# A change to a kernel

A Trainium2 kernel in raw Bass. Each change is traced through the code before it is run; then its result is given, and at the end why.

## The inputs

The reference program's inputs, by name, type and shape:

~~~text
L0_attn_x: float32 [16, 512, 256]
L0_attn_Wq: float32 [512, 256]
L0_attn_Wkv_down: float32 [64, 256]
L0_attn_Wk_up: float32 [512, 64]
L0_attn_Wv_up: float32 [512, 64]
L0_attn_Wo: float32 [256, 512]
L0_ffn_w_gate: float32 [704, 256]
L0_ffn_w_up: float32 [704, 256]
L0_ffn_w_down: float32 [256, 704]
~~~

## The kernel

This version passes the check below. Parts that the changes do not touch are left out, as marked.

~~~python
from contextlib import ExitStack
import concourse.bass as bass
from concourse import mybir
ALU = mybir.AluOpType
ACT = mybir.ActivationFunctionType
AX = mybir.AxisListType
F32 = mybir.dt.float32
F32R = mybir.dt.float32r
U32 = mybir.dt.uint32
BF16 = mybir.dt.bfloat16
P = 128
BLOCK = 16
EXPONENT = 0x7F800000
MAGIC = 1.5 * 2.0 ** 22
MAGIC_SQUARE = (2.0 ** 22 / 6) ** 0.5
MAGIC_LEAST = 2.0 ** 24 / 3
LEAST_SCALE = 1e-12
SHRINK = 1.0 + 2.0 ** -22
LN_EPS = 1e-5
SCALE_STEPS = 4
ROUND_STEPS = 3
class At:
    def __init__(self, c, k=0, i=None):
        self.c, self.k, self.i = c, k, i
    def plus(self, d):
        return At(self.c + d, self.k, self.i)
    def over(self, n):
        return At(self.c // n, self.k // n, self.i)
    def times(self, n, d=0):
        return At(self.c * n + d, self.k * n, self.i)
    def value(self):
        return self.c if self.i is None else self.i * self.k + self.c
    def n(self, per=1, add=0):
        return self.times(per, add).value()
    def any(self, per=1, add=0):
        return self.i is not None or self.c * per + add > 0
    def within(self, n):
        return self.i is not None or 0 <= self.c < n
def transformer_layer(nc, x, Wq, Wkv_down, Wk_up, Wv_up, Wo, w_gate, w_up, w_down, out):
    B, T, D = x.shape
    R = Wkv_down.shape[0]
    HD = Wq.shape[0]
    DH = 64
    H = HD // DH
    I = w_gate.shape[0]
    PAIRS = H // 2
    QH = 4
    QR = P // 4
    CH = T // P
    KD = D // P
    HALF = I // 2
    IB = [(a, min(P, HALF - a)) for a in range(0, HALF, P)]
    NB = len(IB)
    SLOTS = B * H
    assert R == DH == 64 and H == 2 * CH and T == 512 and KD == 2 and HALF % BLOCK == 0 and NB == 3
    assert B % 2 == 0 and B >= 6
    with ExitStack() as ctx:
        def sb(name, shape, dt=F32):
            return ctx.enter_context(nc.sbuf_tensor(name, shape, dt))
        def sem(name):
            return ctx.enter_context(nc.semaphore(name))
        x_in = sb("x_in", [P, 2, CH, D])
        acc = sb("acc", [P, 2, CH, D])
        xn = sb("xn", [P, 2, D])
        xq = sb("xq", [P, 2, D])
        xt_hi = sb("xt_hi", [P, 2, 2 * KD, T], F32R)
        xt_lo = sb("xt_lo", [P, 2, 2 * KD, T], F32R)
        lat = sb("lat", [P, 2, T], F32R)
# ... lines 69 to 74 left out
        with nc.sbuf_tensor("weights_in", [P, 3 * CH * T], F32) as stage:
# ... lines 76 to 88 left out
        x_norm = sb("x_norm", [P, D])
        w_magic = sb("w_magic", [P, 2, HALF], BF16)
        h_magic = sb("h_magic", [P, HALF], BF16)
        x_magic = sb("x_magic", [P, D], BF16)
        NBH, NBX = HALF // BLOCK, D // BLOCK
        h_small = sb("h_small", [P, 2, 4, NBH])
        x_small = sb("x_small", [P, 2, 4, NBX])
# ... lines 96 to 109 left out
        stats = sb("stats", [P, 2, 6])
        mean_var = sb("mean_var", [P, 2, 2])
        rstd = sb("rstd", [P, 2, 2])
        shift = sb("shift", [P, 2, 2])
        minus_half = sb("minus_half", [P, 1])
        MROW = HALF - (NB - 1) * P
        assert MROW % 32 == 0 and MROW + CH <= P
        aflat = acc[:, :, :, :].rearrange("p a b c -> p (a b c)")
        NR = -(-I // P)
# ... lines 119 to 131 left out
        inv_rows = nc.dram_tensor("inv_rows", (2, 4, T // 2), F32).ap()
        def psum(name):
            return ctx.enter_context(nc.psum_tensor(name, [P, 512], F32))
        mx = [psum("mx0"), psum("mx1")]
        st = [psum("st0"), psum("st1")]
        po = psum("po")
        m0, m1, m2 = psum("m0"), psum("m1"), psum("m2")
        x_loaded = [[sem(f"x_loaded{b}{c}") for c in range(CH)] for b in range(2)]
        w_loaded = sem("w_loaded")
# ... lines 141 to 153 left out
        w_lo_done = sem("w_lo_done")
        x_scales = sem("x_scales")
        x_norm_done = sem("x_norm_done")
        x_square = sem("x_square")
        x_magic_done = sem("x_magic_done")
        x_round = sem("x_round")
        x_grid = sem("x_grid")
        xq_done = sem("xq_done")
        stats_step = sem("stats_step")
        var_done = sem("var_done")
        rstd_step = sem("rstd_step")
        shift_step = sem("shift_step")
        xn_done = sem("xn_done")
        xt_psum = sem("xt_psum")
        xt_hi_done = sem("xt_hi_done")
        xt_lo_done = sem("xt_lo_done")
        lat_psum = sem("lat_psum")
        lat_hi_done = sem("lat_hi_done")
        lat_lo_done = sem("lat_lo_done")
        ltok_psum = sem("ltok_psum")
        ltok_part = sem("ltok_part")
        ltok_done = sem("ltok_done")
        q_psum = sem("q_psum")
        q_hi_done = sem("q_hi_done")
# ... lines 178 to 211 left out
        down_taken = sem("down_taken")
        res_loaded = [sem(f"res_loaded{c}") for c in range(CH)]
        wov_psum = sem("wov_psum")
        out_done = sem("out_done")
        out_stored = [[sem(f"out_stored{b}{j}") for j in range(2)] for b in range(2)]
        def next_chunk(t):
            n = t.plus(11).over(2)
            return n if t.c % 2 and n.within(B * CH) else None
        def norm_chunk(t):
            return next_chunk(t.plus(3))
        def q_pair(t):
            m = t.plus(3).over(2)
            return m if t.c % 2 and m.within(B * PAIRS) else None
        def lat_seq(t):
            s = t.over(H).plus(1)
            return s if t.c % H == 4 and s.within(B) else None
        def ltok_seq(t):
            s = t.over(H).plus(1)
            return s if t.c % H == 6 and s.within(B) else None
        def weighed_pair(t):
            m = t.plus(-2).over(2)
            return m if t.c % 2 == 0 and m.within(B * PAIRS) else None
        def scaled_pair(t):
            m = t.plus(-3).over(2)
            return m if t.c % 2 and m.within(B * PAIRS) else None
        def split_pair(t):
            return weighed_pair(t.plus(-2))
        def down_chunk(t):
            n = t.plus(-5).over(2)
            return n if t.c % 2 and n.within(B * CH) else None
        def wov_half(t):
            s = t.over(H).plus(-1)
            m = s.times(2, t.c % H - 2)
            return m if t.c % H in (2, 3) and m.within(B * 2) else None
        LEAD = [At(c) for c in range(-14, 0)]
        TAIL = [At(SLOTS + c) for c in range(6)]
        def lead_slots(slot):
            for t in LEAD:
                slot(t)
        def all_slots(eng, slot):
            for c in range(SLOTS):
                slot(At(c))
            for t in TAIL:
                slot(t)
        def early_jobs():
            yield ("lat", None, P, KD * P, wl_hi[:, :, :].rearrange("p k c -> p (k c)"),
                   wl_lo[:, :, :].rearrange("p k c -> p (k c)"), 1.0)
            for k in range(KD):
                yield ("qk", k, P, H * R, wqk_hi[:, k, :], wqk_lo[:, k, :], DH ** -0.5)
            for m in range(0, PAIRS, 2):
                yield ("wo_t", m, P, 2 * D, wo_t[:, m:m + 2, :].rearrange("p a d -> p (a d)"), None, 1.0)
            for m in range(0, PAIRS, 2):
                yield ("ov", m, P, 2 * D, wov_hi[:, m:m + 2, :].rearrange("p a d -> p (a d)"),
                       wov_lo[:, m:m + 2, :].rearrange("p a d -> p (a d)"), 1.0)
        def late_jobs():
            for w, off in ((gate_w, 0), (up_w, I)):
                for n in range(0, NR, 4):
                    for k in range(KD):
                        rows = min(4 * P, I - n * P)
                        a = off + n * P
                        yield ("gu", (w, k, n, rows), P, rows, wgu_hi[:, k, a:a + rows], wgu_lo[:, k, a:a + rows], 1.0)
            for j in range(2):
                for n, (a, w) in enumerate(IB):
                    yield ("down", (j * HALF + a, w), w, D, wd_hi[0:w, j, n, :], wd_lo[0:w, j, n, :], 0.5)
        spare = aflat[:, (NR + 1) * D:(NR + 1) * D + 8 * NBH].rearrange("p (r k b) -> p r k b", r=2, k=4)
        w_small = [h_small[:, 0, :, :], h_small[:, 1, :, :], spare[:, 0, :, :], spare[:, 1, :, :]]
        def w_set(n):
            return h_norm if n % 2 == 0 else on[:, :]
        EARLY = list(early_jobs())
        JOBS = EARLY + list(late_jobs())
        WBANKS = [st[0], st[1], po, m0]
        LOWS = [sum(job[5] is not None for job in JOBS[:n]) for n in range(len(JOBS) + 1)]
        def lead_work(t):
            i = t.c + 12
            if i < 0:
                return range(0), range(0)
            quants = (min(2 * i, len(WQUANT)), min(2 * i + 2, len(WQUANT)))
            last = [0] * 7 + [len(EARLY)] + [len(EARLY) + 8] * 2 + [len(JOBS)] * 2
            return range(*quants), range(last[i - 1] if i else 0, last[i])
        WQUANT = []
        for w in (gate_w, up_w):
# ... lines 293 to 297 left out
        def _(sp):
            def load_x(s, c):
                if s.c >= 2:
                    sp.wait_ge(xn_done, s.plus(-2).n(CH, c + 1))
                sp.dma_start(x_in[:, s.c % 2, c, :], x[s.value(), c * P:(c + 1) * P, :]).then_inc(x_loaded[s.c % 2][c], 16)
            load_x(At(0), 0)
            full = (I // P) * P
# ... lines 305 to 319 left out
            def place_query(m, u):
                h = 2 * m.c % QH + u
                sp.wait_ge(q_hi_done, m.n(1, 1))
                if u and m.over(2).any():
                    sp.wait_ge(st_psum, m.n(2 * CH, -2 * CH))
                for v in range(2):
                    sp.dma_start(q_hi[v * R:(v + 1) * R, h, :].bitcast(F32), qp_hi[u * R:(u + 1) * R, :].bitcast(F32)).then_inc(q_hi_placed[u], 16)
                sp.wait_ge(q_lo_done, m.n(1, 1))
                sp.dma_start(q_lo[0:R, h, :].bitcast(F32), qp_lo[u * R:(u + 1) * R, :].bitcast(F32)).then_inc(q_lo_placed[u], 16)
            def slot(t):
                m = scaled_pair(t)
                if m is not None:
                    sp.wait_ge(inv_done, m.n(1, 1))
                    sp.dma_start(inv_rows[m.c % 2], inv_den[0:P:QR, m.c % 2, :]).then_inc(inv_stored, 16)
                u = t.plus(1)
                if u.within(SLOTS):
                    sp.wait_ge(neg_done, u.n(1, 1))
                    sp.dma_start(q_lo[R:R + 1, u.c % QH, :].bitcast(F32), neg_max[MROW:MROW + CH, u.c % 2, :].bitcast(F32)).then_inc(neg_placed[u.c % 2], 16)
                if m is not None:
                    sp.wait_ge(inv_stored, m.n(16, 16))
                    for v in range(2):
                        sp.dma_start(inv_b[v * R:(v + 1) * R, :],
                                     inv_rows[m.c % 2, 2 * v:2 * v + 2, :].rearrange("k q -> (k q)").unsqueeze(0).broadcast_to([R, T])).then_inc(inv_spread, 16)
                m = wov_half(t.plus(-1))
                if m is not None:
                    s, j = m.over(2), m.c % 2
                    if t.i is None:
                        sp.wait_ge(out_done, m.n(1, 1))
                    sp.dma_start(out[s.value(), j * 2 * P:(j + 1) * 2 * P, :].rearrange("(c p) d -> p c d", p=P),
                                 acc[:, s.c % 2, 2 * j:2 * j + 2, :]).then_inc(out_stored[s.c % 2][j], 16)
                m = q_pair(t)
                if m is not None:
                    place_query(m, 0)
                d = t.over(2)
                if t.c % 2 == 0 and d.within(B * CH):
                    s, c = d.over(CH), d.c % CH
                    if d.c == 0:
                        sp.wait_ge(w_psum, len(JOBS))
                        sp.wait_ge(wq_done, len(WQUANT))
                    if s.c >= 2:
                        sp.wait_ge(out_stored[s.c % 2][c // 2], s.over(2).n(16))
                    sp.dma_start(acc[:, s.c % 2, c, :], x[s.value(), c * P:(c + 1) * P, :]).then_inc(res_loaded[c], 16)
                n = t.plus(19).over(2)
                if t.c % 2 and CH <= n.c < B * CH:
                    load_x(n.over(CH), n.c % CH)
                if m is not None:
                    place_query(m, 1)
# ... lines 367 to 372 left out
        def _(pool):
# ... lines 374 to 379 left out
            def blocks(ap):
                return ap.rearrange("p (b e) -> p b e", e=BLOCK)
            def times_blocks(dst, src, per_block):
                rows, cols = src.shape
                return pool.tensor_tensor(blocks(dst), blocks(src),
                                          per_block.unsqueeze(2).broadcast_to([rows, cols // BLOCK, BLOCK]), ALU.mult)
            def weight_norm(q):
                w, rows, cols = WQUANT[q]
                if q >= 2:
                    pool.wait_ge(wq_done, q - 1)
                pool.wait_ge(w_scales, SCALE_STEPS * (q + 1))
                times_blocks(w_set(q)[0:rows, 0:cols], w[0:rows, :], w_small[q % 4][0:rows, 3, 0:cols // BLOCK]).then_inc(w_norm_done, 1)
            def weights(t, half):
                for q in lead_work(t)[0][half:half + 1]:
                    w, rows, cols = WQUANT[q]
                    if q == 0:
                        weight_norm(0)
                    if q + 1 < len(WQUANT):
                        weight_norm(q + 1)
                    ratio = w_set(q)[0:rows, 0:cols]
                    pool.wait_ge(w_round, q + 1)
                    pool.tensor_tensor(ratio, ratio, w_magic[0:rows, q % 2, 0:cols], ALU.subtract).then_inc(w_grid, 1)
                    pool.wait_ge(w_grid, q + 1)
                    times_blocks(w[0:rows, :], ratio, w_small[q % 4][0:rows, 1, 0:cols // BLOCK]).then_inc(wq_done, 1)
            def add_keys(t, kc):
                total, last = key_sum[:, t.c % 2, :], probs[:, t.c % 2, kc, :]
                pool.wait_ge(exp_done, t.n(CH, kc + 1))
                if kc == 1:
                    if t.over(2).any():
                        pool.wait_ge(den_psum, t.over(2).n())
                    first = probs[:, t.c % 2, 0, :]
                else:
                    pool.wait_ge(sum_step, t.n(CH - 1, kc - 1))
                    first = total
                pool.tensor_tensor(total, first, last, ALU.add).then_inc(sum_step, 1)
            def slot(t):
                w = t.plus(-1)
                if w.within(SLOTS):
                    add_keys(w, 3)
                m = split_pair(t)
                if m is not None:
                    pool.wait_ge(on_hi_done, m.n(1, 1))
                    pool.tensor_tensor(on_lo[:, m.c % PAIRS, :], on[:, :], on_hi[:, m.c % PAIRS, :].bitcast(F32),
                                       ALU.subtract).then_inc(on_lo_done, 1)
                if w.within(SLOTS):
                    pool.wait_ge(h_magic_done, w.n(1, 1))
                    pool.wait_ge(turned, w.n(1, 2))
                    pool.tensor_tensor(h_norm[:, :], h_norm[:, :], h_magic[:, :], ALU.add).then_inc(h_round, 1)
                    pool.wait_ge(h_round, w.n(1, 1))
                    pool.tensor_tensor(h_norm[:, :], h_norm[:, :], h_magic[:, :], ALU.subtract).then_inc(h_grid, 1)
                    pool.wait_ge(h_grid, w.n(1, 1))
                    times_blocks(hq[:, w.c % 2, 0:HALF], h_norm[:, :], h_small[:, w.c % 2, 1, :]).then_inc(hq_done, 1)
                n = norm_chunk(w)
                if n is not None:
                    pool.wait_ge(x_magic_done, n.n(1, 1))
                    if n.any(1, -1):
                        pool.wait_ge(xt_psum, n.n(1, -1))
                    pool.tensor_tensor(x_norm[:, :], x_norm[:, :], x_magic[:, :], ALU.add).then_inc(x_round, 1)
                    pool.wait_ge(x_round, n.n(1, 1))
                    pool.tensor_tensor(x_norm[:, :], x_norm[:, :], x_magic[:, :], ALU.subtract).then_inc(x_grid, 1)
                    pool.wait_ge(x_grid, n.n(1, 1))
                    times_blocks(xq[:, n.c % 2, :], x_norm[:, :], x_small[:, n.c % 2, 1, :]).then_inc(xq_done, 1)
                n = norm_chunk(t)
                if n is not None:
                    pool.wait_ge(var_done, n.n(1, 1))
                    pool.tensor_tensor(rstd[:, n.c % 2, 1:2], rstd[:, n.c % 2, 0:1], minus_half[:, :],
                                       ALU.pow).then_inc(rstd_step, 1)
                if t.i is None and t.c < 0:
                    weights(t, 0)
                if t.within(SLOTS):
                    if t.any():
                        pool.wait_ge(hq_done, t.n())
                    pool.wait_ge(h_scales, t.n(SCALE_STEPS, SCALE_STEPS))
                    times_blocks(h_norm[:, :], hid[:, t.c % 2, :], h_small[:, t.c % 2, 3, :]).then_inc(h_norm_done, 1)
                if n is not None:
                    if n.any():
                        pool.wait_ge(xq_done, n.n())
                    pool.wait_ge(x_scales, n.n(SCALE_STEPS, SCALE_STEPS))
                    times_blocks(x_norm[:, :], xn[:, n.c % 2, :], x_small[:, n.c % 2, 3, :]).then_inc(x_norm_done, 1)
                if t.i is None and t.c < 0:
                    weights(t, 1)
                if t.within(SLOTS):
                    add_keys(t, 1)
                    add_keys(t, 2)
# ... lines 464 to 466 left out
        def _(act):
            def jobs(numbers):
                for n in numbers:
                    _, _, rows, cols, hi, _, factor = JOBS[n]
                    act.wait_ge(w_psum, n + 1)
                    act.activation(hi, WBANKS[n % 4][0:rows, 0:cols], ACT.Copy, scale=factor).then_inc(w_hi_done, 1)
            def weights(t, half):
                for q in lead_work(t)[0][half:half + 1]:
                    w, rows, cols = WQUANT[q]
                    square = hid[0:rows, q % 2, 0:cols]
                    act.wait_ge(w_norm_done, q + 1)
                    act.activation(square, w_set(q)[0:rows, 0:cols], ACT.Square, scale=MAGIC_SQUARE).then_inc(w_square, 1)
                    act.wait_ge(w_square, q + 1)
                    if q >= 2:
                        act.wait_ge(w_grid, q - 1)
                    act.activation(w_magic[0:rows, q % 2, 0:cols], square, ACT.Copy, bias=MAGIC_LEAST).then_inc(w_magic_done, 1)
            def variance(t):
                n = norm_chunk(t)
                if n is not None:
                    b = n.c % 2
                    act.wait_ge(stats_step, n.n(2, 2))
                    if n.any(1, -1):
                        act.wait_ge(rstd_step, n.n(1, -1))
                    act.activation(rstd[:, b, 0:1], mean_var[:, b, 1:2], ACT.Copy, bias=LN_EPS).then_inc(var_done, 1)
                    act.activation(shift[:, b, 0:1], mean_var[:, b, 0:1], ACT.Copy, scale=-1.0).then_inc(shift_step, 1)
            def slot(t):
                def exp(kc):
                    if t.within(SLOTS):
                        act.wait_ge(st_psum, t.n(CH, kc + 1))
                        if t.over(2).any(CH, kc + 1 - CH):
                            act.wait_ge(pv_done, t.over(2).n(CH, kc + 1 - CH))
                        if kc == 0 and t.any(CH - 1, 1 - CH):
                            act.wait_ge(sum_step, t.n(CH - 1, 1 - CH))
                        act.activation(probs[:, t.c % 2, kc, :], st[kc % 2][:, :], ACT.Exp).then_inc(exp_done, 1)
                if t.within(SLOTS):
                    act.wait_ge(gate_psum, t.n(1, 1))
                    if t.any(1, -1):
                        act.wait_ge(h_norm_done, t.n(1, -1))
                    act.activation(hid[:, t.c % 2, :], m1[:, 0:HALF], ACT.Tanh, scale=0.5).then_inc(tanh_done, 1)
                u = t.plus(1)
                if u.within(SLOTS):
                    act.wait_ge(turned, u.n(1, 1))
                    if u.over(2).any(16):
                        act.wait_ge(neg_placed[u.c % 2], u.over(2).n(16))
                    act.activation(neg_max[MROW:MROW + CH, u.c % 2, :], m2[MROW:MROW + CH, (NB - 1) * P:NB * P], ACT.Copy, scale=-1.0).then_inc(neg_done, 1)
                u = t.plus(-2)
                if u.within(SLOTS):
                    act.wait_ge(turned, u.n(1, 4))
                    act.activation(ht_hi[:, u.c % 4, :, :], m2[:, 0:NB * P].rearrange("p (k q) -> p k q", k=NB),
                                   ACT.Copy).then_inc(ht_hi_done, 1)
                w = t.plus(-1)
                if w.within(SLOTS):
                    act.wait_ge(h_norm_done, w.n(1, 1))
                    act.activation(hid[:, w.c % 2, :], h_norm[:, :], ACT.Square, scale=MAGIC_SQUARE).then_inc(h_square, 1)
                    act.wait_ge(h_square, w.n(1, 1))
                    act.activation(h_magic[:, :], hid[:, w.c % 2, :], ACT.Copy, bias=MAGIC_LEAST).then_inc(h_magic_done, 1)
                n = norm_chunk(w)
                if n is not None:
                    act.wait_ge(x_norm_done, n.n(1, 1))
                    act.activation(xq[:, n.c % 2, :], x_norm[:, :], ACT.Square, scale=MAGIC_SQUARE).then_inc(x_square, 1)
                    act.wait_ge(x_square, n.n(1, 1))
                    act.activation(x_magic[:, :], xq[:, n.c % 2, :], ACT.Copy, bias=MAGIC_LEAST).then_inc(x_magic_done, 1)
                m = split_pair(t)
                if m is not None:
                    act.wait_ge(on_done, m.n(1, 1))
                    if m.over(PAIRS).any(2):
                        act.wait_ge(wov_psum, m.over(PAIRS).n(2))
                    act.activation(on_hi[:, m.c % PAIRS, :], on[:, :], ACT.Copy).then_inc(on_hi_done, 1)
                if t.c >= 0:
                    variance(t)
                exp(0)
                m = q_pair(t)
                if m is not None:
                    act.wait_ge(q_psum, m.n(1, 1))
                    if m.any(1, -1):
                        for u in range(2):
                            act.wait_ge(q_hi_placed[u], m.n(2 * 16))
                    act.activation(qp_hi[:, :], m1[:, :], ACT.Copy).then_inc(q_hi_done, 1)
                exp(1)
                exp(2)
                exp(3)
                s = lat_seq(t)
                if s is not None:
                    act.wait_ge(lat_psum, s.n(1, 1))
                    act.activation(lat[:, s.c % 2, :], m1[:, :], ACT.Copy).then_inc(lat_hi_done, 1)
                    act.activation(lat1[0:R, s.c % 2, :], m1[0:R, :], ACT.Copy).then_inc(lat_hi_done, 1)
                n = next_chunk(t)
                if n is not None:
                    c, b = n.c % CH, n.over(CH).c % 2
                    act.wait_ge(xt_psum, n.n(1, 1))
                    act.activation(xt_hi[:, b, :, c * P:(c + 1) * P], m2[:, :].rearrange("p (k q) -> p k q", k=2 * KD),
                                   ACT.Copy).then_inc(xt_hi_done, 1)
                s = ltok_seq(t)
                if s is not None:
                    act.wait_ge(ltok_psum, s.n(1, 1))
                    act.activation(lat_tok[:, s.c % 2, :, 0:R], m1[:, :].rearrange("p (c r) -> p c r", c=CH)[:, :, 0:R],
                                   ACT.Copy).then_inc(ltok_part, 1)
                n = norm_chunk(t)
                if n is not None:
                    s, c, b = n.over(CH), n.c % CH, n.c % 2
                    act.wait_ge(rstd_step, n.n(1, 1))
                    act.wait_ge(shift_step, n.n(2, 1))
                    act.activation(shift[:, b, 1:2], shift[:, b, 0:1], ACT.Copy, scale=rstd[:, b, 1:2]).then_inc(shift_step, 1)
                    act.wait_ge(shift_step, n.n(2, 2))
                    if n.any(1, -1):
                        act.wait_ge(xt_psum, n.n(1, -1))
                    act.activation(xn[:, b, :], x_in[:, s.c % 2, c, :], ACT.Identity, scale=rstd[:, b, 1:2],
                                   bias=shift[:, b, 1:2]).then_inc(xn_done, 1)
            for t in LEAD:
                jobs(lead_work(t)[1])
                variance(t)
                weights(t, 0)
                slot(t)
                weights(t, 1)
            all_slots(act, slot)
        @block.vector
        def _(dve):
            def scales(src, small, step, done, spare=None):
                rows, cols = src.shape
                b = src.rearrange("p (b e) -> p b e", e=BLOCK)
                least = 2 * LEAST_SCALE if step is h_scales else LEAST_SCALE
                largest, shrunk = (small[:, 0, :], small[:, 2, :]) if spare is None else (spare[:, 0, :], spare[:, 1, :])
                dve.tensor_reduce(largest, b, AX.X, ALU.max, apply_absolute_value=True).then_inc(step, 1)
                dve.wait_ge(step, done.n(SCALE_STEPS, 1))
                dve.tensor_scalar(shrunk, largest, SHRINK / 6.0, SHRINK * least, ALU.mult, ALU.max).then_inc(step, 1)
                dve.tensor_scalar(small[:, 1, :], largest, 1.0 / 6.0, least, ALU.mult, ALU.max).then_inc(step, 1)
                dve.wait_ge(step, done.n(SCALE_STEPS, 2))
                dve.reciprocal(small[:, 3, :], shrunk).then_inc(step, 1)
            def to_grid(a, e, step, done):
                dve.tensor_scalar(e.bitcast(U32), a.bitcast(U32), EXPONENT, None, ALU.bitwise_and).then_inc(step, 1)
                dve.wait_ge(step, done.n(ROUND_STEPS, 1))
                dve.tensor_scalar(e, e, 1.0, MAGIC, ALU.max, ALU.mult).then_inc(step, 1)
                dve.wait_ge(step, done.n(ROUND_STEPS, 2))
                dve.tensor_tensor(a, a, e, ALU.add).then_inc(step, 1)
            def jobs(numbers):
                for n in numbers:
                    _, _, rows, cols, hi, lo, factor = JOBS[n]
                    if lo is not None:
                        dve.wait_ge(w_hi_done, n + 1)
                        dve.scalar_tensor_tensor(lo, WBANKS[n % 4][0:rows, 0:cols], factor, hi.bitcast(F32),
                                                 ALU.mult, ALU.subtract).then_inc(w_lo_done, 1)
            def max_rows(t, qc):
                u = t.plus(2)
                if u.within(SLOTS):
                    dve.wait_ge(mx_psum, u.n(CH, qc + 1))
                    dve.tensor_reduce(hq[:, (u.c + 1) % 2, HALF + qc:HALF + qc + 1], mx[qc % 2][:, :], AX.X, ALU.max).then_inc(mx_taken, 1)
            def weight_scales(q):
                w, rows, cols = WQUANT[q]
                if q in (0, NR, 2 * NR):
                    dve.wait_ge(f_loaded[q // NR], 16 * (2 if q < 2 * NR else 1))
                if q >= 4:
                    dve.wait_ge(wq_done, q - 3)
                scales(w[0:rows, :], w_small[q % 4][0:rows, :, 0:cols // BLOCK], w_scales, At(q))
            def weights(t, half):
                for q in lead_work(t)[0][half:half + 1]:
                    w, rows, cols = WQUANT[q]
                    for a in range(q + 2 if q else 0, min(q + 3, len(WQUANT))):
                        weight_scales(a)
                    ratio = w_set(q)[0:rows, 0:cols]
                    dve.wait_ge(w_magic_done, q + 1)
                    dve.tensor_tensor(ratio, ratio, w_magic[0:rows, q % 2, 0:cols], ALU.add).then_inc(w_round, 1)
            def slot(t):
                n = norm_chunk(t)
                if n is not None:
                    s, c, b = n.over(CH), n.c % CH, n.c % 2
                    chunk = x_in[:, s.c % 2, c, :]
                    dve.wait_ge(x_loaded[s.c % 2][c], s.over(2).n(16, 16))
                    dve.bn_stats(stats[:, b, :], chunk).then_inc(stats_step, 1)
                    dve.wait_ge(stats_step, n.n(2, 1))
                    dve.bn_aggr(mean_var[:, b, :], stats[:, b, :]).then_inc(stats_step, 1)
                if t.i is None and t.c < 0:
                    weights(t, 0)
                max_rows(t, 0)
                max_rows(t, 1)
                if t.within(SLOTS):
                    h = hid[:, t.c % 2, :]
                    dve.wait_ge(tanh_done, t.n(1, 1))
                    dve.scalar_tensor_tensor(h, h, 1.0, m1[:, 0:HALF], ALU.add, ALU.mult).then_inc(silu_done, 1)
                if t.within(SLOTS):
                    dve.wait_ge(up_psum, t.n(1, 1))
                    dve.wait_ge(silu_done, t.n(1, 1))
                    dve.tensor_tensor(h, h, m0[:, 0:HALF], ALU.mult).then_inc(hid_done, 1)
                if t.within(SLOTS):
                    dve.wait_ge(hid_done, t.n(1, 1))
                    if t.any(1, -1):
                        dve.wait_ge(hq_done, t.n(1, -1))
                    scales(h, h_small[:, t.c % 2, :, :], h_scales, t,
                           m0[:, HALF:HALF + 2 * NBH].rearrange("p (k b) -> p k b", k=2))
                u = t.plus(-2)
# ... lines 656 to 660 left out
                if m is not None:
                    dve.wait_ge(q_hi_done, m.n(1, 1))
                    if m.any():
                        for u in range(2):
                            dve.wait_ge(q_lo_placed[u], m.n(16))
                    dve.tensor_tensor(qp_lo[:, :], m1[:, :], qp_hi[:, :].bitcast(F32), ALU.subtract).then_inc(q_lo_done, 1)
                m = weighed_pair(t)
                if m is not None:
                    dve.wait_ge(den_psum, m.n(1, 1))
                    if m.any(1, -1):
                        dve.wait_ge(inv_stored, m.n(16, -16))
                    dve.reciprocal(inv_den[:, m.c % 2, :], m2[:, 0:T // 2]).then_inc(inv_done, 1)
                d = down_chunk(t)
                if d is not None:
                    a = acc[:, d.over(CH).c % 2, d.c % CH, :]
                    dve.wait_ge(res_loaded[d.c % CH], d.over(CH).n(16, 16))
                    dve.wait_ge(down_psum, d.n(1, 1))
                    dve.tensor_tensor(a, m0[:, 0:D], a, ALU.add).then_inc(down_taken, 1)
                max_rows(t, 2)
                max_rows(t, 3)
                m = scaled_pair(t)
                if m is not None:
                    dve.wait_ge(inv_spread, m.n(32, 32))
                    dve.wait_ge(pv_done, m.n(CH, CH))
                    if m.any():
                        dve.wait_ge(on_hi_done, m.n())
                        dve.wait_ge(on_lo_done, m.n())
                    dve.tensor_tensor(on[:, :], po[:, :], inv_b[:, :], ALU.mult).then_inc(on_done, 1)
                s = ltok_seq(t)
                if s is not None:
                    whole = lat_tok[:, s.c % 2, :, 0:R]
                    dve.wait_ge(ltok_part, s.n(1, 1))
                    dve.tensor_tensor(whole, m1[:, :].rearrange("p (c r) -> p c r", c=CH)[:, :, R:P], whole,
                                      ALU.add).then_inc(ltok_done, 1)
                s = lat_seq(t)
                if s is not None:
                    dve.wait_ge(lat_hi_done, s.n(2, 1))
                    low = lat[R:P, s.c % 2, :]
                    dve.tensor_tensor(low, m1[R:P, :], low.bitcast(F32), ALU.subtract).then_inc(lat_lo_done, 1)
                if n is not None:
                    dve.wait_ge(xn_done, n.n(1, 1))
                    if n.any(1, -1):
                        dve.wait_ge(xq_done, n.n(1, -1))
                    scales(xn[:, b, :], x_small[:, b, :, :], x_scales, n)
                if t.i is None and t.c < 0:
                    weights(t, 1)
                m = next_chunk(t)
                if m is not None:
                    c, v = m.c % CH, m.over(CH).c % 2
                    dve.wait_ge(xt_hi_done, m.n(1, 1))
                    dve.tensor_tensor(xt_lo[:, v, :, c * P:(c + 1) * P], m2[:, :].rearrange("p (k q) -> p k q", k=2 * KD),
                                      xt_hi[:, v, :, c * P:(c + 1) * P].bitcast(F32), ALU.subtract).then_inc(xt_lo_done, 1)
                m = wov_half(t)
                if m is not None:
                    s, j = m.over(2), m.c % 2
                    a = acc[:, s.c % 2, 2 * j:2 * j + 2, :].rearrange("p c d -> p (c d)")
                    dve.wait_ge(wov_psum, m.n(1, 1))
                    dve.wait_ge(down_taken, m.n(2, 2))
                    dve.tensor_tensor(a, m0[:, :], a, ALU.add).then_inc(out_done, 1)
            dve.memset(lat1[R:R + 1, :, :].bitcast(F32), 1.0).then_inc(ones_ready, 1)
            dve.memset(hq[:, :, :], 0.0).then_inc(ones_ready, 1)
            dve.memset(ones[:, :], 1.0).then_inc(ones_ready, 1)
            dve.memset(wd_hi[:, :, NB - 1, :].bitcast(F32), 0.0).then_inc(ones_ready, 1)
            dve.memset(wd_lo[:, :, NB - 1, :].bitcast(F32), 0.0).then_inc(ones_ready, 1)
            for t in LEAD:
                js = lead_work(t)[1]
                jobs(js)
                slot(t)
            all_slots(dve, slot)
        @block.tensor
        def _(pe):
            def limbs(dst, terms):
                ms = [m for lh, ll, rh, rl in terms for m in ((lh, rh), (lh, rl), (ll, rh))]
                for n, (a, b) in enumerate(ms):
                    last = pe.matmul(dst, a, b, start=(n == 0), stop=(n == len(ms) - 1))
                return last
            QUANTS = {}
            for n, job in enumerate(JOBS):
# ... lines 739 to 743 left out
            def jobs(numbers):
                for n in numbers:
                    kind, index = JOBS[n][:2]
                    bank = WBANKS[n % 4]
                    if n == 0:
                        pe.wait_ge(const_ready, 3)
                        pe.wait_ge(w_loaded, 16 * 8)
                    if n in QUANTS:
                        pe.wait_ge(wq_done, QUANTS[n])
                    if n >= 4:
                        pe.wait_ge(w_hi_done, n - 3)
                        pe.wait_ge(w_lo_done, LOWS[n - 3])
                    if kind == "gu":
                        w, k, a, rows = index
                        for r in range(0, rows, P):
                            m = min(P, rows - r)
                            last = pe.transpose(bank[:, r:r + m], w[0:m, a + r // P, k * P:(k + 1) * P], ident[0:m, 0:m])
                    elif kind == "down":
                        a, w = index
                        for k in range(KD):
                            last = pe.transpose(bank[0:w, k * P:(k + 1) * P], down_w[:, k, a:a + w], ident[:, :])
                    elif kind == "lat":
                        for k in range(KD):
                            last = pe.transpose(bank[:, k * P:(k + 1) * P], latw[:, k * P:(k + 1) * P], ident[:, :])
                    elif kind == "qk":
                        for m in range(PAIRS):
                            last = pe.matmul(bank[:, m * P:(m + 1) * P], wq_w[:, m, index * P:(index + 1) * P],
                                             wk_bd[:, m, :], start=True, stop=True)
                    elif kind == "wo_t":
                        for m in range(2):
                            for k in range(KD):
                                last = pe.transpose(bank[:, m * D + k * P:m * D + (k + 1) * P],
                                                    wo_w[:, k, (index + m) * P:(index + m + 1) * P], ident[:, :])
                    else:
                        pe.wait_ge(w_hi_done, n - 1)
                        for m in range(2):
                            last = pe.matmul(bank[:, m * D:(m + 1) * D], wv_bd[:, index + m, :], wo_t[:, index + m, :],
                                             start=True, stop=True)
                    last.then_inc(w_psum, 1)
            def m0_free(t):
                if wov_half(t) is not None:
                    pe.wait_ge(out_done, wov_half(t).n(1, 1))
                elif down_chunk(t) is not None:
                    pe.wait_ge(down_taken, down_chunk(t).n(1, 1))
                elif t.within(SLOTS):
                    pe.wait_ge(h_scales, t.n(SCALE_STEPS, SCALE_STEPS))
            def m1_free(t):
                if q_pair(t) is not None:
                    pe.wait_ge(q_lo_done, q_pair(t).n(1, 1))
                elif ltok_seq(t) is not None:
                    pe.wait_ge(ltok_done, ltok_seq(t).n(1, 1))
                elif lat_seq(t) is not None:
                    pe.wait_ge(lat_hi_done, lat_seq(t).n(2, 2))
                    pe.wait_ge(lat_lo_done, lat_seq(t).n(1, 1))
                elif t.within(SLOTS):
                    pe.wait_ge(silu_done, t.n(1, 1))
            def turned_taken(t):
                if t.plus(1).within(SLOTS):
                    pe.wait_ge(neg_done, t.n(1, 2))
                if t.plus(-2).within(SLOTS):
                    pe.wait_ge(ht_lo_done, t.n(1, -1))
            def m2_free(t):
                if next_chunk(t) is not None:
                    pe.wait_ge(xt_lo_done, next_chunk(t).n(1, 1))
                elif weighed_pair(t) is not None:
                    pe.wait_ge(inv_done, weighed_pair(t).n(1, 1))
                else:
                    turned_taken(t)
            def query_scores(t, qc):
                u = t.plus(2)
                if u.within(SLOTS):
                    s, m = u.over(H), u.over(2)
                    if qc == 0:
                        pe.wait_ge(q_hi_placed[u.c % 2], m.n(2 * 16, 2 * 16))
                        pe.wait_ge(lat_hi_done, s.n(2, 2))
                        pe.wait_ge(lat_lo_done, s.n(1, 1))
                    if u.any(CH, qc - 1):
                        pe.wait_ge(mx_taken, u.n(CH, qc - 1))
                    pe.matmul(mx[qc % 2][:, :], q_hi[:, u.c % QH, qc * P:(qc + 1) * P], lat[:, s.c % 2, :],
                              start=True, stop=True).then_inc(mx_psum, 1)
            def turn(t):
                u, w = t.plus(-2), t.plus(1)
                if u.within(SLOTS) or w.within(SLOTS):
                    m2_free(t.plus(-1))
                if u.within(SLOTS):
                    pe.wait_ge(hq_done, u.n(1, 1))
                    for k in range(NB - 1):
                        pe.transpose(m2[:, k * P:(k + 1) * P], hq[:, t.c % 2, k * P:(k + 1) * P], ident[:, :])
                if w.within(SLOTS):
                    pe.wait_ge(mx_taken, w.n(CH, CH))
                if u.within(SLOTS) or w.within(SLOTS):
                    pe.transpose(m2[:, (NB - 1) * P:NB * P], hq[:, t.c % 2, (NB - 1) * P:NB * P], ident[:, :]).then_inc(turned, 1)
            def key_scores(t, kc):
                if t.within(SLOTS):
                    s, h = t.over(H), t.c % QH
                    if kc == 0:
                        pe.wait_ge(q_lo_placed[t.c % 2], t.over(2).n(16, 16))
                        pe.wait_ge(neg_placed[t.c % 2], t.over(2).n(16, 16))
                    if t.any(CH, kc - 1):
                        pe.wait_ge(exp_done, t.n(CH, kc - 1))
                    keys = slice(kc * P, (kc + 1) * P)
                    pe.matmul(st[kc % 2][:, :], lat[:, s.c % 2, keys], q_hi[:, h, :], start=True, stop=False)
                    pe.matmul(st[kc % 2][:, :], lat1[:, s.c % 2, keys], q_lo[:, h, :], start=False, stop=True).then_inc(st_psum, 1)
            def into_hidden(t, dst, first, done):
                s, c, j = t.over(H), t.c % H // 2, t.c % 2
                b, tok, cols = s.c % 2, slice(c * P, (c + 1) * P), slice(first + j * HALF, first + (j + 1) * HALF)
                limbs(dst[:, 0:HALF], [(xt_hi[:, b, KD + k, tok], xt_lo[:, b, KD + k, tok], wgu_hi[:, k, cols],
                                        wgu_lo[:, k, cols]) for k in range(KD)]).then_inc(done, 1)
            def gate(t):
                if t.within(SLOTS):
                    m1_free(t.plus(-1))
                    into_hidden(t, m1, 0, gate_psum)
            def up(t):
                if t.within(SLOTS):
                    m0_free(t.plus(-1))
                    into_hidden(t, m0, I, up_psum)
            def weigh(t):
                m = weighed_pair(t)
                if m is not None:
                    s = m.over(PAIRS)
                    if m.any():
                        pe.wait_ge(on_done, m.n())
                    pe.wait_ge(ltok_done, s.n(1, 1))
                    for kc in range(CH):
                        pe.wait_ge(exp_done, m.n(2 * CH, CH + kc + 1))
# ... lines 869 to 872 left out
            def weights_sum(t):
                m = weighed_pair(t)
                if m is not None:
                    if t.plus(-2).within(SLOTS) or t.plus(1).within(SLOTS):
                        turned_taken(t)
                    else:
                        m2_free(t.plus(-1))
                    pe.wait_ge(sum_step, m.n(2 * (CH - 1), 2 * (CH - 1)))
                    for k in range(4):
                        last = pe.matmul(m2[k * QR:(k + 1) * QR, 0:T // 2], ones[:, :],
                                         key_sum[:, k // 2, k % 2 * T // 2:(k % 2 + 1) * T // 2], start=True, stop=True)
                    last.then_inc(den_psum, 1)
            def slot(t):
# ... lines 886 to 948 left out
                if n is not None:
                    pe.wait_ge(xn_done, n.n(1, 1))
                    pe.wait_ge(xq_done, n.n(1, 1))
                    for v, src in enumerate((xn, xq)):
                        for k in range(KD):
                            last = pe.transpose(m2[:, (v * KD + k) * P:(v * KD + k + 1) * P],
                                                src[:, n.c % 2, k * P:(k + 1) * P], ident[:, :])
                    last.then_inc(xt_psum, 1)
                m = wov_half(t)
                if m is not None:
# ... lines 959 to 981 left out
_INS = ['L0_attn_x', 'L0_attn_Wq', 'L0_attn_Wkv_down', 'L0_attn_Wk_up', 'L0_attn_Wv_up', 'L0_attn_Wo',
        'L0_ffn_w_gate', 'L0_ffn_w_up', 'L0_ffn_w_down']
def kernel(**inputs):
# ... lines 985 to 990 left out
    for name in _INS:
        a = _np.ascontiguousarray(inputs[name])
        arrays[f"in_{name}_dram"] = a
        args.append(nc.dram_tensor(f"in_{name}_dram", a.shape, _mybir.dt.from_np(a.dtype), kind="ExternalInput").ap())
    shape = inputs['L0_attn_x'].shape
    out = nc.dram_tensor("out_dram", shape, _mybir.dt.float32, kind="ExternalOutput").ap()
# ... lines 997 to 999 left out
~~~

## The check

Each version is built for the chip and then run in the instruction-level simulator with its race detector on. The run must end, and the outputs must be finite and agree with the reference within bounds. A version can fail by a data race, a semaphore race, a deadlock, NaN or inf, wrong values, a read of memory that it has not written, or a refusal by the build. The simulator fills memory that was never written with NaN and refuses most reads of bytes that still belong to an earlier tile.

## Change 1, to the kernel above

~~~diff
--- before.py
+++ after.py
@@ -219,6 +219,8 @@
             return n if t.c % 2 and n.within(B * CH) else None
         def norm_chunk(t):
             return next_chunk(t.plus(3))
+        def centre_chunk(t):
+            return norm_chunk(t.plus(-1))
         def q_pair(t):
             m = t.plus(3).over(2)
             return m if t.c % 2 and m.within(B * PAIRS) else None
@@ -429,7 +431,7 @@
                     pool.tensor_tensor(h_norm[:, :], h_norm[:, :], h_magic[:, :], ALU.subtract).then_inc(h_grid, 1)
                     pool.wait_ge(h_grid, w.n(1, 1))
                     times_blocks(hq[:, w.c % 2, 0:HALF], h_norm[:, :], h_small[:, w.c % 2, 1, :]).then_inc(hq_done, 1)
-                n = norm_chunk(w)
+                n = centre_chunk(w)
                 if n is not None:
                     pool.wait_ge(x_magic_done, n.n(1, 1))
                     if n.any(1, -1):
@@ -451,6 +453,7 @@
                         pool.wait_ge(hq_done, t.n())
                     pool.wait_ge(h_scales, t.n(SCALE_STEPS, SCALE_STEPS))
                     times_blocks(h_norm[:, :], hid[:, t.c % 2, :], h_small[:, t.c % 2, 3, :]).then_inc(h_norm_done, 1)
+                n = centre_chunk(t)
                 if n is not None:
                     if n.any():
                         pool.wait_ge(xq_done, n.n())
@@ -520,12 +523,23 @@
                     act.activation(hid[:, w.c % 2, :], h_norm[:, :], ACT.Square, scale=MAGIC_SQUARE).then_inc(h_square, 1)
                     act.wait_ge(h_square, w.n(1, 1))
                     act.activation(h_magic[:, :], hid[:, w.c % 2, :], ACT.Copy, bias=MAGIC_LEAST).then_inc(h_magic_done, 1)
-                n = norm_chunk(w)
+                n = centre_chunk(w)
                 if n is not None:
                     act.wait_ge(x_norm_done, n.n(1, 1))
                     act.activation(xq[:, n.c % 2, :], x_norm[:, :], ACT.Square, scale=MAGIC_SQUARE).then_inc(x_square, 1)
                     act.wait_ge(x_square, n.n(1, 1))
                     act.activation(x_magic[:, :], xq[:, n.c % 2, :], ACT.Copy, bias=MAGIC_LEAST).then_inc(x_magic_done, 1)
+                n = centre_chunk(t)
+                if n is not None:
+                    s, c, b = n.over(CH), n.c % CH, n.c % 2
+                    act.wait_ge(rstd_step, n.n(1, 1))
+                    act.wait_ge(shift_step, n.n(2, 1))
+                    act.activation(shift[:, b, 1:2], shift[:, b, 0:1], ACT.Copy, scale=rstd[:, b, 1:2]).then_inc(shift_step, 1)
+                    act.wait_ge(shift_step, n.n(2, 2))
+                    if n.any(1, -1):
+                        act.wait_ge(xt_psum, n.n(1, -1))
+                    act.activation(xn[:, b, :], x_in[:, s.c % 2, c, :], ACT.Identity, scale=rstd[:, b, 1:2],
+                                   bias=shift[:, b, 1:2]).then_inc(xn_done, 1)
                 m = split_pair(t)
                 if m is not None:
                     act.wait_ge(on_done, m.n(1, 1))
@@ -561,17 +575,6 @@
                     act.wait_ge(ltok_psum, s.n(1, 1))
                     act.activation(lat_tok[:, s.c % 2, :, 0:R], m1[:, :].rearrange("p (c r) -> p c r", c=CH)[:, :, 0:R],
                                    ACT.Copy).then_inc(ltok_part, 1)
-                n = norm_chunk(t)
-                if n is not None:
-                    s, c, b = n.over(CH), n.c % CH, n.c % 2
-                    act.wait_ge(rstd_step, n.n(1, 1))
-                    act.wait_ge(shift_step, n.n(2, 1))
-                    act.activation(shift[:, b, 1:2], shift[:, b, 0:1], ACT.Copy, scale=rstd[:, b, 1:2]).then_inc(shift_step, 1)
-                    act.wait_ge(shift_step, n.n(2, 2))
-                    if n.any(1, -1):
-                        act.wait_ge(xt_psum, n.n(1, -1))
-                    act.activation(xn[:, b, :], x_in[:, s.c % 2, c, :], ACT.Identity, scale=rstd[:, b, 1:2],
-                                   bias=shift[:, b, 1:2]).then_inc(xn_done, 1)
             for t in LEAD:
                 jobs(lead_work(t)[1])
                 variance(t)
@@ -629,9 +632,8 @@
                 n = norm_chunk(t)
                 if n is not None:
                     s, c, b = n.over(CH), n.c % CH, n.c % 2
-                    chunk = x_in[:, s.c % 2, c, :]
                     dve.wait_ge(x_loaded[s.c % 2][c], s.over(2).n(16, 16))
-                    dve.bn_stats(stats[:, b, :], chunk).then_inc(stats_step, 1)
+                    dve.bn_stats(stats[:, b, :], x_in[:, s.c % 2, c, :]).then_inc(stats_step, 1)
                     dve.wait_ge(stats_step, n.n(2, 1))
                     dve.bn_aggr(mean_var[:, b, :], stats[:, b, :]).then_inc(stats_step, 1)
                 if t.i is None and t.c < 0:
@@ -686,37 +688,39 @@
                         dve.wait_ge(on_hi_done, m.n())
                         dve.wait_ge(on_lo_done, m.n())
                     dve.tensor_tensor(on[:, :], po[:, :], inv_b[:, :], ALU.mult).then_inc(on_done, 1)
+                n = centre_chunk(t)
+                if n is not None:
+                    b = n.c % 2
+                    dve.wait_ge(xn_done, n.n(1, 1))
+                    if n.any(1, -1):
+                        dve.wait_ge(xq_done, n.n(1, -1))
+                    scales(xn[:, b, :], x_small[:, b, :, :], x_scales, n)
+                s = lat_seq(t)
+                if s is not None:
+                    dve.wait_ge(lat_hi_done, s.n(2, 1))
+                    low = lat[R:P, s.c % 2, :]
+                    dve.tensor_tensor(low, m1[R:P, :], low.bitcast(F32), ALU.subtract).then_inc(lat_lo_done, 1)
+                if t.i is None and t.c < 0:
+                    weights(t, 1)
+                m = next_chunk(t)
+                if m is not None:
+                    c, v = m.c % CH, m.over(CH).c % 2
+                    dve.wait_ge(xt_hi_done, m.n(1, 1))
+                    dve.tensor_tensor(xt_lo[:, v, :, c * P:(c + 1) * P], m2[:, :].rearrange("p (k q) -> p k q", k=2 * KD),
+                                      xt_hi[:, v, :, c * P:(c + 1) * P].bitcast(F32), ALU.subtract).then_inc(xt_lo_done, 1)
+                m = wov_half(t)
+                if m is not None:
+                    s, j = m.over(2), m.c % 2
+                    a = acc[:, s.c % 2, 2 * j:2 * j + 2, :].rearrange("p c d -> p (c d)")
+                    dve.wait_ge(wov_psum, m.n(1, 1))
+                    dve.wait_ge(down_taken, m.n(2, 2))
+                    dve.tensor_tensor(a, m0[:, :], a, ALU.add).then_inc(out_done, 1)
                 s = ltok_seq(t)
                 if s is not None:
                     whole = lat_tok[:, s.c % 2, :, 0:R]
                     dve.wait_ge(ltok_part, s.n(1, 1))
                     dve.tensor_tensor(whole, m1[:, :].rearrange("p (c r) -> p c r", c=CH)[:, :, R:P], whole,
                                       ALU.add).then_inc(ltok_done, 1)
-                s = lat_seq(t)
-                if s is not None:
-                    dve.wait_ge(lat_hi_done, s.n(2, 1))
-                    low = lat[R:P, s.c % 2, :]
-                    dve.tensor_tensor(low, m1[R:P, :], low.bitcast(F32), ALU.subtract).then_inc(lat_lo_done, 1)
-                if n is not None:
-                    dve.wait_ge(xn_done, n.n(1, 1))
-                    if n.any(1, -1):
-                        dve.wait_ge(xq_done, n.n(1, -1))
-                    scales(xn[:, b, :], x_small[:, b, :, :], x_scales, n)
-                if t.i is None and t.c < 0:
-                    weights(t, 1)
-                m = next_chunk(t)
-                if m is not None:
-                    c, v = m.c % CH, m.over(CH).c % 2
-                    dve.wait_ge(xt_hi_done, m.n(1, 1))
-                    dve.tensor_tensor(xt_lo[:, v, :, c * P:(c + 1) * P], m2[:, :].rearrange("p (k q) -> p k q", k=2 * KD),
-                                      xt_hi[:, v, :, c * P:(c + 1) * P].bitcast(F32), ALU.subtract).then_inc(xt_lo_done, 1)
-                m = wov_half(t)
-                if m is not None:
-                    s, j = m.over(2), m.c % 2
-                    a = acc[:, s.c % 2, 2 * j:2 * j + 2, :].rearrange("p c d -> p (c d)")
-                    dve.wait_ge(wov_psum, m.n(1, 1))
-                    dve.wait_ge(down_taken, m.n(2, 2))
-                    dve.tensor_tensor(a, m0[:, :], a, ALU.add).then_inc(out_done, 1)
             dve.memset(lat1[R:R + 1, :, :].bitcast(F32), 1.0).then_inc(ones_ready, 1)
             dve.memset(hq[:, :, :], 0.0).then_inc(ones_ready, 1)
             dve.memset(ones[:, :], 1.0).then_inc(ones_ready, 1)
~~~

### Trace

**Step 1. Inventory, in diff order.**
- Schedule: new helper `centre_chunk(t)` = `norm_chunk(t.plus(-1))`.
- Pool, rounding block (`x_magic_done`, `x_round`, `x_grid`, `xq_done`; `x_norm`, `xq`): keyed to `centre_chunk(w)` instead of `norm_chunk(w)`.
- Pool, `x_norm` product (`x_scales`, `x_norm_done`): keyed to `centre_chunk(t)`. The `rstd` power stays on `norm_chunk(t)`.
- ACT, square/magic block (`xq`, `x_magic`): keyed to `centre_chunk(w)`.
- ACT, `shift`/`xn` block (`rstd_step`, `shift_step`, `xt_psum`, `xn_done`): moved from the end of the slot to before `split_pair`, on `centre_chunk(t)`.
- DVE, `chunk` inlined in `bn_stats`.
- DVE, `scales(xn...)` on `centre_chunk(t)`, before `lat_seq`; the `ltok_seq` block goes to the end of the slot.

**Step 2. Slot numbers.** `next_chunk` needs odd t.c and gives n = (t+11)/2, so chunk n is transposed at t = 2n-11. `norm_chunk` gives t = 2n-14 (even). `centre_chunk(t)` gives t = 2n-13 (odd), and `centre_chunk(w)` with w = t-1 gives t = 2n-12 (even).
Before the change, `xn`, scales and `x_norm` ran at 2n-14 and rounding at 2n-13. Now they run at 2n-13 and 2n-12. For chunk 0: statistics at -14, centring at -13, rounding at -12, transposes at -11. For a middle chunk, n = 10: 6, 7, 8, 9. For the last chunk, n = B*CH-1, all four fall at SLOTS-16 to SLOTS-13, inside the main range. Rounding therefore still precedes the transpose by one slot.

**Step 3. Semaphore counts of the moved ACT block.** Does `shift_step` still alternate? `variance(n)` adds one at 2n-14, the centring adds one at 2n-13, and `variance(n+1)` follows at 2n-12. The values are 2n+1 then 2n+2, so `act.wait_ge(shift_step, n.n(2, 1))` and `n.n(2, 2)` keep their meaning.
For `xn[:, b, :]`, `act.wait_ge(xt_psum, n.n(1, -1))` asks for chunks 0 to n-2 transposed. Chunk n-2 is the previous user of that half and is transposed at 2n-15, two slots earlier. Closed.

**Step 4. Small buffers with a longer life.** Can `bn_aggr` of chunk n overwrite `mean_var[:, b, :]` while `variance(n-2)` reads it? DVE, at slot 2n-15, waits `xn_done` ≥ n for chunk n-1. ACT is a strict FIFO, so `variance(n-2)` lies before that centring. No conflict.
Can the Pool power for n overwrite `rstd[:, b, 1:2]` while the centring of n-2 reads it? Pool waits `var_done` ≥ n+1, which ACT raises after the centring of n-2 at 2n-17. Also ordered.
`x_in` is reloaded by `load_x` under `xn_done`, which is still the last reader's count.

**Step 5. DVE reorder.** Does the late `ltok_seq` cross something it needs? It occurs at t.c % 8 == 6 (H = 2*CH = 8), an even slot. `centre_chunk` and `next_chunk` are odd, `lat_seq` is at 4, and `wov_half` is at 2 and 3. Only the lead `weights(t, 1)` at t = -2 could come between. Its list depends on the length of WQUANT, whose construction is partly left out, so that point remains unsettled here.

**Step 6. Lead slots: rounding of x against the weight work.** In the lead, ACT runs, per slot, `jobs(...)`, `variance(t)`, `weights(t, 0)`, `slot(t)`, `weights(t, 1)`. Pool has `weights(t, 0)` inside its slot, after the rounding block and the power. `lead_work` sets i = t.c + 12 and is empty for i < 0, so weight work starts at t = -12 with quants `range(0, 2)`, and half 0 is q = 0.
The suspicion: rounding of chunk 0 used to sit at -13, before any weight work, and now sits at -12, on the first weight slot. Does each engine's order still permit it?

- ACT at -12: `jobs` is empty (`last[0]` is 0). `variance(-12)` handles chunk 1, which needs statistics issued at the head of DVE's slot -12 and is satisfiable. Then `weights(-12, 0)`, q = 0, issues `act.wait_ge(w_norm_done, q + 1)`, that is ≥ 1.
- `w_norm_done` is raised only in Pool's `weight_norm`. The call for q = 0 is `if q == 0: weight_norm(0)` inside Pool's `weights(t, 0)` at t = -12.
- Pool at -12: w = -13, `add_keys` and the hidden block are skipped, and `centre_chunk(-13)` = `next_chunk(-11)` gives n = 0. So Pool issues `pool.wait_ge(x_magic_done, n.n(1, 1))`, that is ≥ 1, before it reaches `weights`.
- `x_magic_done` is raised only by ACT's block under `centre_chunk(w)`. For chunk 0 that block lies in ACT's `slot(-12)`, after `weights(-12, 0)`.

ACT waits for Pool's `weight_norm(0)`, and Pool waits for ACT's magic of chunk 0. Each producer stands behind its own queue's wait.

**Step 7. Could something break the cycle?** Was the magic of chunk 0 possibly made earlier? ACT's slot -13 has w = -14, and `centre_chunk(-14)` = `next_chunk(-12)` has an even t.c and gives None. So `x_magic_done` is 0 when -12 begins.
Could `w_norm_done` come from elsewhere? The printed Pool code calls `weight_norm` only in `weights`. The Pool preamble and the Pool lead loop are left out, but the `q == 0` branch makes the first call itself.
Could the engines run past a wait? The Trainium skill's PSUM page states that the ScalarE and GpSimdE queues are strict FIFO, so a later instruction cannot raise the count.

In the old order, rounding of chunk 0 was at -13, where both `weights` lists are empty. The next one, chunk 1 at -11, met a `weight_norm(2)` already issued by Pool's `weights` at q = 1 in slot -12. In the new order, chunk 1 at -10 would likewise be fine, because q = 4 is normalised at q = 3 in slot -11. Only the first weight slot lacks this lead.

**Step 8. DVE and the rest at that moment.** DVE at -12 issues statistics for chunk 1 and weight scales 0 to 2, then waits `w_magic_done` ≥ 1, which ACT never reaches. PE's transposes of chunk 0 at -11 need `xq_done` ≥ 1, which Pool never raises. No engine holds an increment that would release the others.

**Step 9. Weighing.** The counts, double buffers and DVE reorder close, except the `ltok` point of step 5, which would be met only later. The cycle of step 6 does not depend on timing: on every schedule ACT stops at `w_norm_done` ≥ 1 and Pool at `x_magic_done` ≥ 1, in lead slot -12. No new operand shape or memory raises a doubt about the build, and no unordered access was found before that slot. The forecast is a deadlock.

Verdict before the run: it deadlocks (chance of passing: 3 in 100).

### Result

The version deadlocked.

~~~text
DeadlockException: Deadlock detected!
simulate(): machine quiescent with 40 timeline(s) still parked — deadlock:
  core 0 I-15086: parked on SemWait { wait: SyncWait { sync_type: semaphore, id: 131, ant_name: Some("xq_done"), wait_mode: sem_ge_imm, wait_value: Some(1), wait_reg: None }, receive_overhead_ns: 29 }
  core 0 I-1668: parked on SemWait { wait: SyncWait { sync_type: semaphore, id: 128, ant_name: Some("x_magic_done"), wait_mode: sem_ge_imm, wait_value: Some(1), wait_reg: None }, receive_overhead_ns: 35 }
[cut]
~~~

## Trying a fix

Step 6 found this fault: the parked wait for `x_magic_done` ≥ 1 is Pool's, rounding chunk 0 at slot -12, and the one for `xq_done` ≥ 1 is likely PE's at -11. ACT's slot must precede its `weights(t, 0)`, so the magic comes first and the later centring stays.

~~~diff
--- before.py
+++ after.py
@@ -579,6 +579,6 @@
                 jobs(lead_work(t)[1])
                 variance(t)
+                slot(t)
                 weights(t, 0)
-                slot(t)
                 weights(t, 1)
             all_slots(act, slot)
~~~

At -12 ACT now makes the magic of chunk 0 from `x_norm_done` of slot -13, so Pool passes its rounding and reaches `weight_norm(0)`. At odd slots ACT's centring and `xt_hi` need Pool's power and `xq_done` from slot -12 or later even ones, never the same slot's weight work. No count or buffer changes. The left-out PE order and the moved `ltok_seq` block in the steady slots remain the risk. Chance of passing: 85 in 100.

The patched version passed the check.

The run confirms that the cycle is gone and no second fault showed in the simulator; the patched version was not run on a chip. The patch cures the fault and keeps the change. The cause's "must precede" is too strong: Pool's rounding could instead follow its `weights(t, 0)`. "from slot -12 or later even ones" misses -13, whose centring needs the power of -14. Given up: lead weight work ahead of ACT's centring and `xt_hi` copy.

## Why change 1 failed

The deciding rule is the code's order on each engine, with the Trainium skill's PSUM page on the strict FIFO of ScalarE and GpSimdE: an increment that stands behind its own queue's wait cannot release the other queue while that wait is unmet, so two queues deadlock when each wait can be met only by the increment behind the other's wait. Before the change the same blocks met chunk 0 at -13, where `lead_work` is empty. By that page a chip would hang too; not run.

The trace in hindsight. Steps 6 and 7 decided it, and the run of the patched version bears them out. The recount agrees: slots 2n-14, 2n-13, 2n-12 and 2n-11, and chunk 1 at -10 with q = 4 normalised at q = 3 in slot -11. Step 5 left the `ltok` order open because the WQUANT construction is partly left out; the patched version keeps that order and passes in the simulator. Step 7 noted that Pool's preamble and lead loop are unseen.

To carry over. When a block that hands data between two in-order engines is shifted by a slot, check the slot it lands in for other work that hands data the opposite way, and compare the order of the two on each engine, first trip included.
